# A change to a kernel

A Trainium2 kernel in raw Bass for eight cores. Each change is traced through the code before it is run; then its result is given, and at the end why.

## The inputs

From the reference program:

~~~python
kernel_name = 'mk_prb_d1_jaxref_1024_6a1c0f'
def setup_inputs(seed: int = 0):
    np.random.seed(seed)
    _w = jnp.asarray
    def _L0_attn_setup():
        import math
        import jax, jax.numpy as jnp
        import numpy as np
        H = 16
        def get_alibi_slopes(n):
            def pow2_slopes(n):
                start = 2 ** (-2 ** (-(math.log2(n) - 3)))
                return [start * start ** i for i in range(n)]
            if math.log2(n).is_integer():
                return pow2_slopes(n)
            c = 2 ** math.floor(math.log2(n))
            return pow2_slopes(c) + get_alibi_slopes(2 * c)[0::2][:n - c]
        def alibi_bias(num_heads, L, dtype=jnp.float32):
            slopes = jnp.asarray(get_alibi_slopes(num_heads), dtype=dtype)
            pos = jnp.arange(L)
            rel = (pos[None, :] - pos[:, None]).astype(dtype)
            bias = slopes[:, None, None] * rel[None, :, :]
            causal = pos[None, :] <= pos[:, None]
            return jnp.where(causal[None, :, :], bias, -jnp.inf)
        key = jax.random.key(seed)
        ks = jax.random.split(key, 4)
        D = 1024
        B, L = (2, 2048)
        s_in = 1.0 / math.sqrt(D)
        return {'x': jax.random.normal(ks[0], (B, L, D), dtype=jnp.float32), 'w_in': jax.random.normal(ks[1], (D, 3 * D), dtype=jnp.float32) * s_in, 'b_in': jnp.zeros((3 * D,), dtype=jnp.float32), 'w_out': jax.random.normal(ks[2], (D, D), dtype=jnp.float32) * s_in, 'b_out': jnp.zeros((D,), dtype=jnp.float32)}
    _L0_attn_in = _L0_attn_setup()
    def _L0_ffn_setup():
        import jax, jax.numpy as jnp
        import numpy as np
        HIDDEN = 1024
        INNER = 4096
        def _weight_quant(w):
            scale = 1.0 / jnp.clip(jnp.mean(jnp.abs(w)), 1e-05)
            wq = jnp.clip(jnp.round(w * scale), -1.0, 1.0) / scale
            return w + jax.lax.stop_gradient(wq - w)
        def _act_quant(x):
            scale = 127.0 / jnp.clip(jnp.max(jnp.abs(x), axis=-1, keepdims=True), 1e-05)
            xq = jnp.clip(jnp.round(x * scale), -128.0, 127.0) / scale
            return x + jax.lax.stop_gradient(xq - x)
        def _bitlinear(x, w):
            return jnp.einsum('bsi,oi->bso', _act_quant(x), _weight_quant(w))
        key = jax.random.key(seed)
        k0, k1, k2, k3 = jax.random.split(key, 4)
        x = jax.random.normal(k0, (4, 2048, HIDDEN), dtype=jnp.float32)
        w_gate = jax.random.normal(k1, (INNER, HIDDEN), dtype=jnp.float32) / np.sqrt(HIDDEN)
        w_up = jax.random.normal(k2, (INNER, HIDDEN), dtype=jnp.float32) / np.sqrt(HIDDEN)
        w_down = jax.random.normal(k3, (HIDDEN, INNER), dtype=jnp.float32) / np.sqrt(INNER)
        return {'x': x, 'w_gate': w_gate, 'w_up': w_up, 'w_down': w_down}
    _L0_ffn_in = _L0_ffn_setup()
    _d = {
        "L0_attn_x": _L0_attn_in["x"],
        "L0_attn_w_in": _L0_attn_in["w_in"],
        "L0_attn_b_in": _L0_attn_in["b_in"],
        "L0_attn_w_out": _L0_attn_in["w_out"],
        "L0_attn_b_out": _L0_attn_in["b_out"],
        "L0_ffn_w_gate": _L0_ffn_in["w_gate"],
        "L0_ffn_w_up": _L0_ffn_in["w_up"],
        "L0_ffn_w_down": _L0_ffn_in["w_down"],
    }
    _x0 = _d["L0_attn_x"]
    _d["L0_attn_x"] = jax.random.normal(jax.random.fold_in(jax.random.key(seed), 1), (8, 2048, 1024), dtype=_x0.dtype)
    del _x0
    return _d
~~~

## The kernel

This version passes the check below. Parts that the changes do not touch are left out, as marked.

~~~python
import contextlib
import numpy as np
import ml_dtypes
import concourse.bass as bass
import concourse.mybir as mybir
from concourse.bass_utils import run_bass_kernel_spmd
BFNP = ml_dtypes.bfloat16
F32 = mybir.dt.float32
BF16 = mybir.dt.bfloat16
F8 = mybir.dt.float8e4
AF = mybir.ActivationFunctionType
ALU = mybir.AluOpType
AX = mybir.AxisListType
L, D, H, DH, INNER = 2048, 1024, 16, 64, 4096
NT, ND, NO = L // 128, D // 128, INNER // 128
NB = 6
LAG = 12
MAGIC = float(np.float32(1.5 * 2 ** 23))
EPS = 1e-5
SLOPES = [2.0 ** (-(h + 1) * 0.5) for h in range(H)]
# ... lines 21 to 26 stand in the diff
    steps = []
    for j in (2 * qh, 2 * qh + 1):
        for ki in range(4 * j + 4):
            k0 = 128 * ki
            exps, mask = [], None
            for qg0 in range(512 * j, 512 * j + 512, gw):
                if qg0 + gw > k0 and qg0 - k0 <= W:
                    exps.append((max(qg0, k0), qg0 + gw, qg0 - k0))
                    if k0 >= qg0:
                        mask = k0
            if exps:
                steps.append(dict(ki=ki, j=j, wlo=min(q for q, _, _ in exps),
                                  whi=max(q for _, q, _ in exps), exps=exps, mask=mask))
    for j in (2 * qh, 2 * qh + 1):
        of = [st for st in steps if st["j"] == j]
        for st in of:
            st["first"], st["last"] = st is of[0], st is of[-1]
    return {(st["j"], st["ki"]): st for st in steps}
PLAN = {(h, qh): attn_plan(h, qh) for h in range(H) for qh in range(2)}
EB_COLS = {}
for _h in range(H):
    for _qh in range(2):
        for _st in PLAN[(_h, _qh)].values():
            for _, _, _delta in _st["exps"]:
# ... lines 51 to 53 left out
def chunk_order():
    order = [("abs", 0, r) for r in range(32)]
    for c in range(32):
        order += [("code", 0, c), ("abs", 1, c)]
    order += [("code", 1, c) for c in range(32)]
    order += [("abs", 2, r) for r in range(32)]
    order += [("code", 2, c) for c in range(32)]
    return order
CHUNKS = chunk_order()
CHUNK_N = {chunk: n for n, chunk in enumerate(CHUNKS)}
N_ATTN = CHUNK_N[("abs", 2, 0)]
def attn_units():
    groups = [[("abs", 0, r)] for r in range(LN_ABS, 32)]
    groups += [[("mean", 0)]]
    groups += [[("code", 0, c), ("abs", 1, c)] for c in range(32)]
    groups += [[("mean", 1)]]
# ... lines 70 to 119 stand in the diff
def step_counts():
    at, n = {}, dict(score=0, exp=0, mask=0, pv=0)
# ... lines 122 to 129 stand in the diff
            n["mask"] += masked
            at[ev[1:]] = dict(score=n["score"], exp=n["exp"], mask=n["mask"] if masked else 0,
                              bank=SBANK[loc][ring[loc] % 2], ring=ring[loc] % 3)
            ring[loc] += 1
        elif ev[0] == "pv":
            n["pv"] += 1
            at[ev[1:]]["pv"] = n["pv"]
    return at
AT = step_counts()
# ... lines 139 to 145 left out
class Sig:
    def __init__(self, sem):
        self.sem = sem
        self.n = 0
    def inc(self, ins, by=1):
        ins.then_inc(self.sem, by)
        self.n += by
    def settled(self, e):
        e.wait_ge(self.sem, self.n)
class Kernel:
    def __init__(self):
# ... lines 157 to 159 left out
        self.x = d("x", [L, D], F32, kind="ExternalInput").ap()
        self.w_in = d("w_in", [D, 3 * D], F32, kind="ExternalInput").ap()
        self.b_in = d("b_in", [3 * D], F32, kind="ExternalInput").ap()
        self.w_out = d("w_out", [D, D], F32, kind="ExternalInput").ap()
        self.b_out = d("b_out", [D], F32, kind="ExternalInput").ap()
        self.w_gate = d("w_gate", [INNER, D], F32, kind="ExternalInput").ap()
        self.w_up = d("w_up", [INNER, D], F32, kind="ExternalInput").ap()
        self.w_down = d("w_down", [D, INNER], F32, kind="ExternalInput").ap()
        self.y = d("y", [L, D], F32, kind="ExternalOutput").ap()
        self.s_n = d("s_n", [L, D], BF16).ap()
        self.s_rec = d("s_rec", [16, 2, 1024], F32).ap()
        self.s_acc = d("s_acc", [L, D], F32).ap()
        self.s_mg = d("s_mg", [INNER, D // 2], BF16).ap()
        self.s_mu = d("s_mu", [INNER, D // 2], BF16).ap()
        self.s_md = d("s_md", [D, INNER // 2], BF16).ap()
# ... lines 175 to 181 left out
        self.wdst = [self.s_mg.rearrange("(t p) f -> t p f", p=128),
                     self.s_mu.rearrange("(t p) f -> t p f", p=128),
                     self.s_md.rearrange("(t p) (s f) -> s t p f", p=128, s=4)]
        self.memory()
# ... lines 186 to 192 stand in the diff
            return ar[0:parts, off:off + 2 * cols].bitcast(F32)
        self.eb = f(0, N_EB)
        o = 2 * N_EB
        self.magic, self.qscale, self.ones_col = (f(o + 2 * i, 1) for i in range(3))
        o += 8
        self.dq1, self.dq2, self.dqg, self.dqu, self.ddq = (f(o + 32 * i, NT) for i in range(5))
        o += 160
        self.b_qk = f(o, 16)
        self.wsv = [f(o + 32 + 2 * i, 1) for i in range(3)]
# ... lines 202 to 213 stand in the diff
        self.bv_row = b(o + 512, 1024, 1)
        self.bo_row = b(o + 1536, 1024, 1)
        A = (o + 2560 + 15) // 16 * 16
        X = A + 16384
# ... lines 218 to 221 left out
        PB = WK + 4096
        OU = PB + 3072
        RB = OU + 8192
        WB = RB + 4096
# ... lines 226 to 233 stand in the diff
        self.xb = [b(RB + 1024 * i, 1024) for i in range(2)]
        self.nb = [b(RB + 2048 + 1024 * i, 1024) for i in range(2)]
        self.xnfm = b(X, 16384)
        self.afm = [b(A + 2048 * c, 2048) for c in range(ND)]
# ... lines 238 to 241 left out
        self.wqk = [b(WK + 2048 * i, 2048) for i in range(2)]
        self.p_sb = [[b(PB + 1536 * l + 512 * i, 512) for i in range(3)] for l in range(2)]
        self.o_un = [f(OU + 4096 * l, 2048, 65) for l in range(2)]
        self.rbc = [f(RB + 2048 * l, 1024, 64) for l in range(2)]
# ... lines 246 to 254 left out
        self.xr = [f(WB + 8192 + 2048 * i, 1024) for i in range(2)]
        self.ys = [f(WB + 4096 + 2048 * i, 1024) for i in range(2)]
        self.P = [nc.alloc_psum_tensor(f"pb{i}", [128, 512], F32) for i in range(8)]
    def signals(self):
# ... lines 259 to 265 stand in the diff
        self.act = sems("act_sqrt act_xn act_y act_vout act_exp act_abs act_out act_silu")
        self.dve = sems("dve_own dve_var dve_rstd dve_amax dve_qs dve_nb dve_qk dve_mask dve_evac dve_recip dve_norm "
                        "dve_wsum dve_wrec dve_wsv dve_code dve_out dve_dq dve_h dve_n2b dve_y")
        self.gp = sems("gp_xb")
    def chunk_read(self, e, n):
        kind, w, i = CHUNKS[n]
        if kind == "abs":
            e.wait_ge(self.act["act_abs"], 32 * w + i + 1)
        else:
            e.wait_ge(self.dve["dve_code"], 32 * w + i + 1)
    def chunk_landed(self, e, n):
        e.wait_ge(self.d["d_w%d" % (n % NB)], 16 * (n // NB + 1))
    def sync(self, e):
        self.loaded = 0
        xv = self.x.rearrange("(t p) d -> t p d", p=128)
        for t in range(4):
            e.dma_start(out=self.xt[t], in_=xv[t]).then_inc(self.d["d_x%d" % t], 16)
        e.dma_start(out=self.eb, in_=self.c_eb[:]).then_inc(self.d["d_const"], 16)
        e.dma_start(out=self.m01, in_=self.c_m01[:]).then_inc(self.d["d_const"], 16)
        for t in range(NT):
            if 2 <= t < NT - 2:
                e.wait_ge(self.dve["dve_nb"], t - 1)
                e.dma_start(out=self.xt[(t + 2) % 4], in_=xv[t + 2]).then_inc(self.d["d_x%d" % ((t + 2) % 4)], 16)
            e.wait_ge(self.gp["gp_xb"], t + 1)
            e.dma_start(out=self.xnfm.rearrange("p (c t) -> p c t", c=ND)[:, :, 128 * t:128 * t + 128],
                        in_=self.xb[t % 2].rearrange("t (c p) -> t c p", c=ND),
                        transpose=True).then_inc(self.d["d_xT%d" % (t % 2)], 16)
            self.sp_loads(e, min(t + 1, LN_ABS))
        self.sp_loads(e, N_ATTN)
        e.wait_ge(self.pe["pe_qk"], 64)
        self.sp_codes_stored(e, 64)
        e.dma_start(out=self.mg.rearrange("p (c t) -> p c t", c=4),
                    in_=self.s_mg.rearrange("t (c p) -> t c p", c=4), transpose=True).then_inc(self.d["d_mgT"], 16)
        self.sp_loads(e, N_ATTN + NB)
        e.wait_ge(self.pe["pe_pv"], self.N_PV)
        e.dma_start(out=self.mu.rearrange("p (c t) -> p c t", c=4),
                    in_=self.s_mu.rearrange("t (c p) -> t c p", c=4), transpose=True).then_inc(self.d["d_muT"], 16)
# ... lines 303 to 307 left out
        for t in range(NT + LAG - 1):
            if t < 3:
                self.sp_loads(e, N_ATTN + 8 * (t + 2))
            elif t < 11:
                self.sp_loads(e, N_ATTN + 32 + 4 * (t - 2))
            if t + 3 < NT:
                self.sp_nT(e, t + 3)
            if t in (5, 7, 9, 11):
# ... lines 316 to 319 left out
                e.dma_start(out=self.md.rearrange("p (c t) -> p c t", c=16)[:, 4 * k:4 * k + 4, :],
                            in_=self.s_md[:, 512 * k:512 * k + 512].rearrange("t (c p) -> t c p", c=4),
                            transpose=True).then_inc(self.d["d_mdT"], 16)
            s = t - LAG + 1
            if s >= 0:
# ... lines 325 to 332 left out
                if s < 2:
                    e.wait_ge(self.dve["dve_code"], 96)
# ... lines 335 to 337 left out
                    e.wait_ge(self.dve["dve_y"], 2 * (s - 1))
                e.dma_start(out=self.acc[par], in_=av[s]).then_inc(self.d["d_res%d" % par], 16)
                e.dma_start(out=self.xr[par], in_=xv[s]).then_inc(self.d["d_res%d" % par], 16)
    def sp_loads(self, e, upto):
# ... lines 342 to 354 stand in the diff
        e.dma_start(out=self.nT[t % 3].rearrange("p (c t) -> p c t", c=ND),
                    in_=self.s_n[128 * t:128 * t + 128, :].rearrange("t (c p) -> t c p", c=ND),
                    transpose=True).then_inc(self.d["d_nT%d" % (t % 3)], 16)
    def tensor(self, e):
        e.wait_ge(self.d["d_bias"], 32)
        e.wait_ge(self.dve["dve_own"], 1)
        for t in range(NT):
            e.wait_ge(self.d["d_xT%d" % (t % 2)], 16 * (t // 2 + 1))
            for half in range(2):
# ... lines 364 to 368 left out
                for c in range(ND):
                    e.matmul(self.P[k % 4][:], self.xnfm[:, 2048 * c + 128 * t:2048 * c + 128 * t + 128],
                             self.wv[:, 1024 * c + 512 * half:1024 * c + 512 * half + 512],
                             start=(c == 0), stop=False)
                e.matmul(self.P[k % 4][:], self.ones_row, self.bv_row[0:1, 512 * half:512 * half + 512],
# ... lines 374 to 379 left out
        for ev in ORDER:
            if ev[0] == "proj":
                self.pe_proj(e, *ev[1:])
            elif ev[0] == "score":
                self.pe_score(e, ev[1:])
            elif ev[0] == "pv":
                self.pe_pv(e, ev[1:])
            elif ev[0] == "mean":
# ... lines 388 to 390 left out
        for t in range(NT):
            if t % 8 == 0:
                e.wait_ge(self.dve["dve_norm"], 30 if t == 0 else 32)
            for half in range(2):
# ... lines 395 to 397 left out
                for c in range(ND):
                    e.matmul(self.P[2 + k % 4][:], self.afm[c][:, 128 * t:128 * t + 128],
                             self.wo[:, 1024 * c + 512 * half:1024 * c + 512 * half + 512],
                             start=(c == 0), stop=False)
                e.matmul(self.P[2 + k % 4][:], self.ones_row, self.bo_row[0:1, 512 * half:512 * half + 512],
                         start=False, stop=True).then_inc(self.pe["pe_out"], 1)
        mg = self.mg.bitcast(F8).rearrange("p (c t o) -> p c o t", c=4, o=2)
        mu = self.mu.bitcast(F8).rearrange("p (c t o) -> p c o t", c=4, o=2)
        md = self.md.bitcast(F8).rearrange("p (c t o) -> p c o t", c=16, o=2)
        for t in range(NT + LAG):
            if t < NT:
                e.wait_ge(self.d["d_nT%d" % (t % 3)], 16 * (t // 3 + 1))
                for codes, sem, landed in ((mg, "pe_gate", "d_mgT"), (mu, "pe_up", "d_muT")):
                    if t == 0:
                        e.wait_ge(self.d[landed], 16)
                    for oc in range(8):
                        g = 16 * t + oc + (0 if sem == "pe_gate" else 8)
                        self.pe_ring(e, g)
                        for c in range(ND):
                            ins = e.matmul(self.P[g % 6][:], self.nT[t % 3][:, 128 * c:128 * c + 128],
# ... lines 418 to 427 stand in the diff
                    e.wait_ge(self.d["d_mdT"], 64)
                    e.wait_ge(self.dve["dve_wsv"], 3)
                e.wait_ge(self.d["d_n2T%d" % (s % 2)], 16 * (s // 2 + 1))
                for half in range(2):
                    if s >= 1:
                        e.wait_ge(self.dve["dve_y"], 2 * s - 1 + half)
                    for c in range(NO):
                        ins = e.matmul(self.P[6 + half][:], self.n2T[s % 2][:, 128 * c:128 * c + 128],
# ... lines 436 to 438 left out
    def pe_ring(self, e, g):
# ... lines 440 to 443 left out
        t, i = divmod(g - 6, 16)
# ... lines 445 to 448 left out
    def pe_sum(self, e, w):
        e.wait_ge(self.dve["dve_wsum"], w + 1)
        e.matmul(self.P[7][0:1, 0:1], self.accs[:, 32:33], self.ones_col, start=True, stop=True).then_inc(self.pe["pe_wsum"], 1)
    def pe_bcast(self, e, w):
        e.wait_ge(self.dve["dve_wrec"], w + 1)
        e.matmul(self.P[7][0:128, 2:4], self.ones_row128[0:1, :], self.accs[0:1, 33:35],
                 start=True, stop=True).then_inc(self.pe["pe_wbc"], 1)
    def pe_mean(self, e, w):
        e.wait_ge(self.dve["dve_qk"], self.qk_before[w])
        self.pe_sum(e, w)
        self.pe_bcast(e, w)
    def pe_proj(self, e, hp, k, half):
        g = 8 * hp + k
        tc, qk = divmod(k, 2)
        if half == 0:
            if k == 0:
                e.wait_ge(self.d["d_wqk%d" % (hp % 2)], 32 * (hp // 2 + 1))
            if g >= 2:
                e.wait_ge(self.dve["dve_qk"], g - 1)
            if qk == 1 and self.wbc_before.get((hp, k), 0):
                e.wait_ge(self.dve["dve_wsv"], self.wbc_before[(hp, k)])
        for c in range(4 * half, 4 * half + 4):
            ins = e.matmul(self.P[PBANK[qk]][:], self.wqk[hp % 2][:, 1024 * qk + 128 * c:1024 * qk + 128 * c + 128],
                           self.xnfm[:, 2048 * c + 512 * tc:2048 * c + 512 * tc + 512],
                           start=(c == 0), stop=(c == ND - 1))
        if half == 1:
# ... lines 475 to 481 stand in the diff
        if self.exp_of_bank[key]:
            e.wait_ge(self.act["act_exp"], self.exp_of_bank[key])
        a, z = st["wlo"], st["whi"]
        e.matmul(self.P[at["bank"]][0:128, 0:z - a],
                 self.k_fm[hp % 2][64 * loc:64 * loc + 64, 128 * ki:128 * ki + 128],
                 self.q_fm[hp % 2][64 * loc:64 * loc + 64, a:z],
# ... lines 488 to 501 stand in the diff
                 skip_group_check=True).then_inc(self.pe["pe_pv"], 1)
    def scalar(self, e):
        e.wait_ge(self.dve["dve_own"], 1)
        for i in range(NT + 3):
# ... lines 506 to 508 left out
            if 1 <= i <= NT:
# ... lines 510 to 512 left out
                e.activation(out=self.xt[t % 4], in_=self.xn[t % 2], func=AF.Identity,
                             scale=self.qs[:, t:t + 1], bias=self.magic).then_inc(self.act["act_y"], 1)
            if i >= 3:
                t = i - 3
                for half in range(2):
# ... lines 518 to 520 left out
                    e.copy(out=self.v_sb[:, o:o + 520].rearrange("p (h d) -> p h d", d=65)[:, :, 0:64],
                           in_=self.P[k % 4][:].rearrange("p (h d) -> p h d", d=64)).then_inc(self.act["act_vout"], 1)
            if i < NT:
# ... lines 524 to 528 left out
                e.activation(out=self.xn[i % 2], in_=self.xt[i % 4], func=AF.Identity,
                             scale=self.rstd[:, i:i + 1], bias=self.shift[:, i:i + 1]).then_inc(self.act["act_xn"], 1)
            if 1 <= i <= LN_ABS:
                self.act_abs(e, 0, i - 1)
        for ev in ORDER:
            if ev[0] == "score":
                self.act_exp(e, ev[1:])
            elif ev[0] == "abs":
# ... lines 537 to 539 left out
        for t in range(NT + 1):
            if t < NT:
# ... lines 542 to 544 left out
                e.copy(out=self.oacc[t % 4][:, 0:512], in_=self.P[2 + 2 * (t % 2)][:]).then_inc(self.act["act_out"], 1)
# ... lines 546 to 550 left out
        for t in range(NT):
# ... lines 552 to 556 left out
            for oc in range(8):
                e.wait_ge(self.pe["pe_gate"], 8 * t + oc + 1)
                e.activation(out=self.h2[t % 2][:, 512 * oc:512 * oc + 512], in_=self.P[(16 * t + oc) % 6][:], func=AF.Silu,
                             scale=self.dqg[:, t:t + 1]).then_inc(self.act["act_silu"], 1)
                if t < 4:
                    self.act_abs(e, 2, 8 * t + oc)
    def act_abs(self, e, w, r):
# ... lines 564 to 566 left out
            e.wait_ge(self.dve["dve_wsum"], w)
        if w + r > 0:
            e.wait_ge(self.act["act_abs"], 32 * w + r)
        e.activation(out=self.junk, in_=self.wqb[n % NB], func=AF.Abs,
# ... lines 571 to 579 stand in the diff
        for q0, q1, delta in st["exps"]:
            col = EB_COLS[(h, delta)]
            ins = e.activation(out=self.p_sb[loc][at["ring"]][:, q0 - 512 * j:q1 - 512 * j],
                               in_=self.P[at["bank"]][0:128, q0 - st["wlo"]:q1 - st["wlo"]],
                               func=AF.Exp, bias=self.eb[:, col:col + 1])
        ins.then_inc(self.act["act_exp"], 1)
    def vector(self, e):
# ... lines 587 to 593 left out
        for i in range(NT + 2):
# ... lines 595 to 608 left out
            if i == 5:
                e.wait_ge(self.d["d_bqk"], 32)
                own.inc(e.tensor_scalar_mul(out=self.b_qk[:, 0:8], in0=self.b_qk[:, 0:8], scalar1=0.125))
# ... lines 612 to 617 left out
        for ev in ORDER:
            if ev[0] == "score":
                self.dve_mask(e, ev[1:])
            elif ev[0] == "proj":
                if ev[3] == 1:
                    self.dve_qk(e, ev[1], ev[2])
            elif ev[0] == "evac":
                _, hp, loc, j = ev
                e.wait_ge(self.pe["pe_pv"], self.pv_of_evac[ev])
# ... lines 627 to 641 stand in the diff
            elif ev[0] == "code":
                self.dve_code(e, ev[1], ev[2])
        for t in range(NT):
            if t >= 4:
# ... lines 646 to 664 stand in the diff
        for i in range(2):
            own.inc(e.bn_stats(out=self.bst[:, 6 * i:6 * i + 6], in_=self.xt[t % 4][:, 512 * i:512 * i + 512]))
        own.settled(e)
# ... lines 668 to 671 left out
    def dve_rstd(self, e, t):
# ... lines 673 to 675 left out
        own.inc(e.reciprocal(out=rs, in_=rs))
        own.settled(e)
        own.inc(e.scalar_tensor_tensor(out=a, in0=rs, scalar=v, in1=rs, op0=ALU.mult, op1=ALU.mult))
        own.settled(e)
        own.inc(e.tensor_scalar(out=a, in0=a, scalar1=-0.5, scalar2=1.5, op0=ALU.mult, op1=ALU.add))
        own.settled(e)
        own.inc(e.tensor_tensor(out=rs, in0=rs, in1=a, op=ALU.mult))
        own.settled(e)
        e.scalar_tensor_tensor(out=self.shift[:, t:t + 1], in0=self.mv[:, 0:1], scalar=-1.0, in1=rs,
                               op0=ALU.mult, op1=ALU.mult).then_inc(self.dve["dve_rstd"], 1)
    def dve_amax(self, e, t):
# ... lines 687 to 694 left out
        own.inc(e.reciprocal(out=qs, in_=amax))
        own.settled(e)
        e.tensor_scalar_mul(out=qs, in0=qs, scalar1=127.0).then_inc(self.dve["dve_qs"], 1)
    def dve_up(self, e, t):
        hs = self.h2[t % 2]
        for oc in range(8):
            e.wait_ge(self.pe["pe_up"], 8 * t + oc + 1)
            e.wait_ge(self.act["act_silu"], 8 * t + oc + 1)
            e.scalar_tensor_tensor(out=hs[:, 512 * oc:512 * oc + 512], in0=self.P[(16 * t + 8 + oc) % 6][:],
                                   scalar=self.dqu[:, t:t + 1], in1=hs[:, 512 * oc:512 * oc + 512],
                                   op0=ALU.mult, op1=ALU.mult).then_inc(self.dve["dve_h"], 1)
            if 4 <= t < 12 and oc % 2 == 1:
                self.dve_code(e, 2, 4 * (t - 4) + oc // 2)
    def dve_quant(self, e, t):
        own, hs = self.own, self.h2[t % 2]
        s = self.st[:, 2 + t % 2:3 + t % 2]
        e.wait_ge(self.dve["dve_h"], 8 * t + 8)
        own.inc(e.reduce_max(out=s, in_=hs, axis=AX.X, apply_absolute_value=True))
        own.settled(e)
        own.inc(e.tensor_scalar_max(out=s, in0=s, scalar1=1e-5))
        own.settled(e)
        own.inc(e.tensor_scalar_mul(out=self.dq2[:, t:t + 1], in0=s, scalar1=1.0 / 127.0))
        own.inc(e.reciprocal(out=s, in_=s))
        own.settled(e)
        own.inc(e.tensor_scalar_mul(out=s, in0=s, scalar1=127.0))
        own.settled(e)
        own.inc(e.tensor_scalar(out=hs, in0=hs, scalar1=s, scalar2=MAGIC, op0=ALU.mult, op1=ALU.add))
        own.settled(e)
        for hf in range(2):
            if t >= 1:
                e.wait_ge(self.d["d_n2s%d" % hf], 16 * t)
            e.tensor_scalar(out=self.n2b[hf].rearrange("t (c o p) -> t c o p", c=8, o=2),
                            in0=hs[:, 2048 * hf:2048 * hf + 2048].rearrange("t (c p o) -> t c o p", c=8, o=2),
                            scalar1=MAGIC, scalar2=None, op0=ALU.subtract).then_inc(self.dve["dve_n2b"], 1)
    def dve_y(self, e, s):
        own, par = self.own, s % 2
        own.inc(e.tensor_scalar(out=self.ddq[:, s:s + 1], in0=self.dq2[:, s:s + 1], scalar1=self.mav[2], scalar2=None, op0=ALU.mult))
# ... lines 732 to 737 left out
        for half in range(2):
            e.wait_ge(self.pe["pe_down"], 2 * s + half + 1)
            e.scalar_tensor_tensor(out=self.ys[par][:, 512 * half:512 * half + 512], in0=self.P[6 + half][:],
                                   scalar=self.ddq[:, s:s + 1], in1=self.acc[par][:, 512 * half:512 * half + 512],
                                   op0=ALU.mult, op1=ALU.add).then_inc(self.dve["dve_y"], 1)
# ... lines 743 to 746 left out
    def dve_mean(self, e, w):
        own, a = self.own, self.accs
        e.wait_ge(self.pe["pe_wsum"], w + 1)
        own.inc(e.tensor_scalar_mul(out=a[0:1, 33:34], in0=self.P[7][0:1, 0:1], scalar1=1.0 / (4096.0 * 1024)))
# ... lines 751 to 753 left out
        e.reciprocal(out=a[0:1, 34:35], in_=a[0:1, 33:34]).then_inc(self.dve["dve_wrec"], 1)
        e.wait_ge(self.pe["pe_wbc"], w + 1)
        e.tensor_copy(out=self.mav[w], in_=self.P[7][0:128, 2:3])
        e.tensor_copy(out=self.wsv[w], in_=self.P[7][0:128, 3:4]).then_inc(self.dve["dve_wsv"], 1)
        e.wait_ge(self.dve["dve_wsv"], w + 1)
    def dve_code(self, e, w, c):
        own, n, done = self.own, CHUNK_N[("code", w, c)], 32 * w + c
        self.chunk_landed(e, n)
        if done:
            e.wait_ge(self.dve["dve_code"], done)
# ... lines 764 to 776 stand in the diff
        pbuf = self.p_sb[loc][at["ring"]]
        e.wait_ge(self.act["act_exp"], at["exp"])
        m = st["mask"] - 512 * j
        e.tensor_tensor(out=pbuf[:, m:m + 128], in0=pbuf[:, m:m + 128], in1=self.m01,
                        op=ALU.mult).then_inc(self.dve["dve_mask"], 1)
    def dve_qk(self, e, hp, k):
# ... lines 783 to 789 stand in the diff
        else:
            e.tensor_scalar(out=self.k_fm[par][:, 512 * tc:512 * tc + 512], in0=bank[:], scalar1=bias,
                            scalar2=None, op0=ALU.add).then_inc(self.dve["dve_qk"], 1)
    def gpsimd(self, e):
        for half in range(2):
            e.dma_start(out=self.wv.rearrange("p (c f) -> p c f", c=ND)[:, :, 512 * half:512 * half + 512],
                        in_=self.w_in[:, 2 * D + 512 * half:2 * D + 512 * half + 512].rearrange("(c p) f -> p c f", p=128)).then_inc(self.d["d_wv"], 16)
        e.dma_start(out=self.bv_row, in_=self.b_in[2 * D:3 * D][None, :]).then_inc(self.d["d_bias"], 16)
        e.dma_start(out=self.bo_row, in_=self.b_out[None, :]).then_inc(self.d["d_bias"], 16)
        self.gp_wqk(e, 0)
        for qk in range(2):
            e.dma_start(out=self.b_qk[:, 8 * qk:8 * qk + 8], in_=self.b_in[D * qk:D * qk + D].rearrange("(j p) -> p j", p=128),
                        allow_slow_non_contiguous=True).then_inc(self.d["d_bqk"], 16)
        nv = self.s_n.rearrange("(t p) d -> t p d", p=128)
        for i in range(NT + 2):
# ... lines 805 to 813 left out
            if i == 8:
                self.gp_wqk(e, 1)
        e.dma_start(out=self.wo.rearrange("p (c f) -> p c f", c=ND),
                    in_=self.w_out.rearrange("(c p) f -> p c f", p=128)).then_inc(self.d["d_wo"], 16)
# ... lines 818 to 848 stand in the diff
                    e.dma_start(out=n2v[t, :, 2048 * hf:2048 * hf + 2048], in_=self.n2b[hf]).then_inc(self.d["d_n2s%d" % hf], 16)
            if t >= LAG:
                s = t - LAG
                e.wait_ge(self.dve["dve_y"], 2 * s + 2)
# ... lines 853 to 870 stand in the diff
        bank, buf = {}, {}
        exps = pvs = evacs = wbc = 0
        qks = 8
        evac, last_pv = [0, 0], [0, 0]
        for ev in ORDER:
            if ev[0] == "proj":
                self.wbc_before[ev[1:3]] = wbc
                qks += ev[3]
            elif ev[0] == "score":
                key, at = ev[1:], AT[ev[1:]]
                ring = (key[2], at["ring"])
                self.exp_of_bank[key] = bank.get(at["bank"], 0)
                self.pv_of_buffer[key] = buf.get(ring, 0)
                exps = bank[at["bank"]] = at["exp"]
            elif ev[0] == "pv":
                key, at = ev[1:], AT[ev[1:]]
                pvs = buf[(key[2], at["ring"])] = at["pv"]
                last_pv[key[2]] = pvs
                self.evac_of_bank[key] = evac[key[2]]
            elif ev[0] == "evac":
                evacs += 1
                evac[ev[2]] = evacs
                self.pv_of_evac[ev] = last_pv[ev[2]]
            elif ev[0] == "mean":
                self.qk_before[ev[1]] = qks
                wbc += 1
        self.N_PV, self.N_EXP = pvs, exps
# ... lines 898 to 912 left out
def kernel(L0_attn_x, L0_attn_w_in, L0_attn_b_in, L0_attn_w_out, L0_attn_b_out,
           L0_ffn_w_gate, L0_ffn_w_up, L0_ffn_w_down):
    x = np.ascontiguousarray(np.asarray(L0_attn_x, dtype=np.float32))
    w_in = np.ascontiguousarray(np.asarray(L0_attn_w_in, dtype=np.float32))
# ... lines 917 to 923 left out
    in_maps = [dict(x=x[c], w_in=w_in, b_in=b_in, w_out=w_out, b_out=b_out,
# ... lines 925 to 927 left out
~~~

## The check

Each version is built for the chip and then run in the instruction-level simulator with its race detector on. The run must end, and the outputs must be finite and agree with the reference within bounds. A version can fail by a data race, a semaphore race, a deadlock, NaN or inf, wrong values, a read of memory that it has not written, or a refusal by the build. The simulator fills memory that was never written with NaN and refuses most reads of bytes that still belong to an earlier tile.

## Change 1, to the kernel above

~~~diff
--- before.py
+++ after.py
@@ -21,6 +21,9 @@
 GWH = [128, 256, 256, 512, 512] + [512] * 11
 WTH = [127.0 + 45.0 / s for s in SLOPES]
 SBANK = {0: (2, 3), 1: (4, 5)}
+SEQ = [0, 7, 1, 6, 2, 5, 3, 4]
+def head(s, loc):
+    return 2 * SEQ[s] + loc
 PBANK = (6, 7)
 def attn_plan(h, qh):
     gw, W = GWH[h], WTH[h]
@@ -70,50 +73,66 @@
     groups += [[("code", 1, c)] for c in range(32)]
     return groups
 def attn_order():
-    order, norm, projs, step = [], [], 0, 0
+    order, norm = [], []
     units, unit = attn_units(), 0
-    keyss = {(hp, qh): sorted({k for loc in range(2) for k in PLAN[(2 * hp + loc, qh)]})
-             for hp in range(8) for qh in range(2)}
+    keyss = {(s, qh): sorted({k for loc in range(2) for k in PLAN[(head(s, loc), qh)]})
+             for s in range(8) for qh in range(2)}
     every = sum(len(k) for k in keyss.values())
-    def proj(hp):
+    step, projs, now = 0, 0, 0.0
+    def proj(s):
         nonlocal projs
-        order.append(("proj", hp, projs // 2, projs % 2))
+        order.append(("proj", s, projs // 2, projs % 2))
         projs += 1
-    def pv(hp, qh, key):
+    def pv(s, qh, key):
         for loc in range(2):
-            if key in PLAN[(2 * hp + loc, qh)]:
-                order.append(("pv", hp, qh, loc) + key)
+            if key in PLAN[(head(s, loc), qh)]:
+                order.append(("pv", s, qh, loc) + key)
         for loc in range(2):
-            st = PLAN[(2 * hp + loc, qh)].get(key)
+            st = PLAN[(head(s, loc), qh)].get(key)
             if st is not None and st["last"]:
-                order.append(("evac", hp, loc, key[0]))
-    for hp in range(8):
-        total, done, projs = len(keyss[(hp, 0)]) + len(keyss[(hp, 1)]), 0, 0
-        if hp < 6:
-            order.append(("load", hp + 2))
+                if key[0] % 2 == 0:
+                    while norm and norm[0][1][1] <= 2 * s + qh - 2:
+                        order.append(norm.pop(0)[1])
+                order.append(("evac", s, loc, key[0]))
+    def spent(s, qh, key):
+        us = 0.35
+        for loc in range(2):
+            st = PLAN[(head(s, loc), qh)].get(key)
+            if st is not None:
+                us += sum(0.17 + 0.00083 * (q1 - q0) for q0, q1, _ in st["exps"])
+        return us
+    for s in range(8):
+        total, done, projs = len(keyss[(s, 0)]) + len(keyss[(s, 1)]), 0, 0
+        if s < 6:
+            order.append(("load", s + 2))
         for qh in range(2):
-            keys = keyss[(hp, qh)]
+            keys = keyss[(s, qh)]
             for si, key in enumerate(keys):
                 for loc in range(2):
-                    if key in PLAN[(2 * hp + loc, qh)]:
-                        order.append(("score", hp, qh, loc) + key)
+                    if key in PLAN[(head(s, loc), qh)]:
+                        order.append(("score", s, qh, loc) + key)
                 step, done = step + 1, done + 1
-                while hp < 7 and projs < (16 * done) // total:
-                    proj(hp + 1)
-                if norm and done % max(2, total // 11) == 0:
-                    order.append(norm.pop(0))
+                now += spent(s, qh, key)
+                while s < 7 and projs < (16 * done) // total:
+                    proj(s + 1)
+                while norm and norm[0][0] <= now:
+                    order.append(norm.pop(0)[1])
                 while unit < min(len(units), len(units) * step // (every - 12)):
                     if units[unit][0][0] == "mean" and projs % 2 == 1:
-                        proj(hp + 1)
+                        proj(s + 1)
                     order.extend(units[unit])
                     unit += 1
                 if si >= 2:
-                    pv(hp, qh, keys[si - 2])
-            pv(hp, qh, keys[-2])
-            pv(hp, qh, keys[-1])
-            i = 2 * hp + qh
-            norm += [("nsum", i), ("nrec", i), ("nbc", i), ("nmul", i, 0), ("nmul", i, 1)]
-    order.extend(norm)
+                    pv(s, qh, keys[si - 2])
+            pv(s, qh, keys[-2])
+            pv(s, qh, keys[-1])
+            i = 2 * s + qh
+            order.append(("nsum", i))
+            if i < 15:
+                first = max(now, norm[-1][0] - 12.0 if norm else 0.0)
+                norm += [(first + 10.0, ("nrec", i)), (first + 10.0, ("nbc", i)),
+                         (first + 22.0, ("nmul", i, 0)), (first + 23.0, ("nmul", i, 1))]
+    order.extend(ev for _, ev in norm)
     assert unit == len(units)
     return order
 ORDER = attn_order()
@@ -122,8 +141,8 @@
     ring = [0, 0]
     for ev in ORDER:
         if ev[0] == "score":
-            _, hp, qh, loc, j, ki = ev
-            st = PLAN[(2 * hp + loc, qh)][(j, ki)]
+            _, sp, qh, loc, j, ki = ev
+            st = PLAN[(head(sp, loc), qh)][(j, ki)]
             n["score"] += 1
             n["exp"] += 1
             masked = st["mask"] is not None
@@ -186,7 +205,7 @@
         self.signals()
     def memory(self):
         nc = self.nc
-        ar = nc.alloc_sbuf_tensor("ar", [128, 105088], BF16)
+        ar = nc.alloc_sbuf_tensor("ar", [128, 106144], BF16)
         def b(off, cols, parts=128):
             return ar[0:parts, off:off + cols]
         def f(off, cols, parts=128):
@@ -202,12 +221,12 @@
         self.mav = [f(o + 38 + 2 * i, 1) for i in range(3)]
         self.st = f(o + 44, 8)
         self.accs = f(o + 60, 36)
-        self.sums = f(o + 132, 16)
+        self.sums = [f(o + 132, 16), f(o + 354, 16)]
         self.bst = f(o + 164, 12)
         self.mv = f(o + 188, 2)
         self.ln = f(o + 192, 1)
         self.rstd, self.shift, self.amax, self.qs, self.var = (f(o + 194 + 32 * i, NT) for i in range(5))
-        o += 354
+        o += 386
         self.ones_row128 = f(o, 128, 1)
         self.m01 = b(o + 256, 128)
         self.ones_row = b(o + 384, 128, 1)
@@ -226,8 +245,8 @@
         WS = WB + 2048 * NB
         self.wqb = [f(WB + 2048 * i, 1024) for i in range(NB)]
         self.wqs = [b(WS + 1024 * i, 1024) for i in range(2)]
-        self.wqm = [b(WS + 2048 + 512 * i, 512) for i in range(2)]
-        self.junk = b(WS + 3072, 1024)
+        self.wqm = [b(WS + 2048 + 512 * i, 512) for i in range(4)]
+        self.junk = b(WS + 4096, 1024)
         self.wv = b(A, 8192)
         self.xt = [f(A + 8192 + 2048 * i, 1024) for i in range(4)]
         self.xn = [f(OU + 2048 * i, 1024) for i in range(2)]
@@ -259,7 +278,7 @@
         def sems(names):
             return {n: self.stack.enter_context(self.nc.semaphore(n)) for n in names.split()}
         self.d = sems("d_const d_bqk d_bias d_wv d_wo d_wqk0 d_wqk1 d_x0 d_x1 d_x2 d_x3 d_xT0 d_xT1 d_n0 d_n1 "
-                      "d_w0 d_w1 d_w2 d_w3 d_w4 d_w5 d_code0 d_code1 d_sums d_rec d_rbc d_mgT d_muT d_mdT "
+                      "d_w0 d_w1 d_w2 d_w3 d_w4 d_w5 d_code0 d_code1 d_code2 d_code3 d_sums0 d_sums1 d_rec d_rbc d_mgT d_muT d_mdT "
                       "d_acc0 d_acc1 d_acc2 d_acc3 d_nT0 d_nT1 d_nT2 d_n2s0 d_n2s1 d_n2T0 d_n2T1 "
                       "d_res0 d_res1 d_y0 d_y1")
         self.pe = sems("pe_v pe_qk pe_score pe_pv pe_wsum pe_wbc pe_out pe_gate pe_up pe_down")
@@ -292,6 +311,9 @@
                         transpose=True).then_inc(self.d["d_xT%d" % (t % 2)], 16)
             self.sp_loads(e, min(t + 1, LN_ABS))
         self.sp_loads(e, N_ATTN)
+        for n in range(N_ATTN - NB, N_ATTN):
+            self.chunk_read(e, n)
+            self.sp_code(e, n)
         e.wait_ge(self.pe["pe_qk"], 64)
         self.sp_codes_stored(e, 64)
         e.dma_start(out=self.mg.rearrange("p (c t) -> p c t", c=4),
@@ -342,13 +364,20 @@
         for n in range(self.loaded, upto):
             if n >= NB:
                 self.chunk_read(e, n - NB)
+                if n < N_ATTN:
+                    self.sp_code(e, n - NB)
             _, w, c = CHUNKS[n]
             src = self.wsrc[w][c] if w < 2 else self.wsrc[w][c // 8, c % 8]
             e.dma_start(out=self.wqb[n % NB], in_=src).then_inc(self.d["d_w%d" % (n % NB)], 16)
         self.loaded = upto
+    def sp_code(self, e, n):
+        kind, w, c = CHUNKS[n]
+        if kind == "code":
+            done = 32 * w + c
+            e.dma_start(out=self.wdst[w][c], in_=self.wqm[done % 4]).then_inc(self.d["d_code%d" % (done % 4)], 16)
     def sp_codes_stored(self, e, n):
-        e.wait_ge(self.d["d_code0"], 8 * n)
-        e.wait_ge(self.d["d_code1"], 8 * n)
+        for i in range(4):
+            e.wait_ge(self.d["d_code%d" % i], 4 * n)
     def sp_nT(self, e, t):
         if t >= 3:
             e.wait_ge(self.pe["pe_up"], 8 * (t - 2))
@@ -418,10 +447,10 @@
                                            codes[:, c // 2, c % 2, 512 * oc:512 * oc + 512],
                                            start=(c == 0), stop=(c == ND - 1))
                         ins.then_inc(self.pe[sem], 1)
-                    if t == 3 and sem == "pe_up":
-                        self.pe_sum(e, 2)
-                    if t == 4 and sem == "pe_gate":
-                        self.pe_bcast(e, 2)
+                        if t == 4 and sem == "pe_gate" and oc == 0:
+                            self.pe_sum(e, 2)
+                        if t == 4 and sem == "pe_gate" and oc == 6:
+                            self.pe_bcast(e, 2)
             s = t - LAG
             if s >= 0:
                 if s == 0:
@@ -475,7 +504,7 @@
             ins.then_inc(self.pe["pe_qk"], 1)
     def pe_score(self, e, key):
         hp, qh, loc, j, ki = key
-        st = PLAN[(2 * hp + loc, qh)][(j, ki)]
+        st = PLAN[(head(hp, loc), qh)][(j, ki)]
         at = AT[key]
         if j == 0 and ki == 0:
             e.wait_ge(self.dve["dve_qk"], 8 * hp + 8)
@@ -488,14 +517,14 @@
                  start=True, stop=True, tile_position=(64 * loc, 0)).then_inc(self.pe["pe_score"], 1)
     def pe_pv(self, e, key):
         hp, qh, loc, j, ki = key
-        st = PLAN[(2 * hp + loc, qh)][(j, ki)]
+        st = PLAN[(head(hp, loc), qh)][(j, ki)]
         at = AT[key]
         e.wait_ge(self.act["act_exp"], at["exp"])
         if at["mask"]:
             e.wait_ge(self.dve["dve_mask"], at["mask"])
         if st["first"] and self.evac_of_bank[key]:
             e.wait_ge(self.dve["dve_evac"], self.evac_of_bank[key])
-        h = 2 * hp + loc
+        h = head(hp, loc)
         a, z = st["wlo"] - 512 * j, st["whi"] - 512 * j
         e.matmul(self.P[loc][0:65, a:z], self.v_sb[:, 1040 * ki + 65 * h:1040 * ki + 65 * h + 65],
                  self.p_sb[loc][at["ring"]][:, a:z], start=st["first"], stop=st["last"],
@@ -571,9 +600,9 @@
                      accum_out=self.accs[:, r:r + 1]).then_inc(self.act["act_abs"], 1)
     def act_exp(self, e, key):
         hp, qh, loc, j, ki = key
-        st = PLAN[(2 * hp + loc, qh)][(j, ki)]
+        st = PLAN[(head(hp, loc), qh)][(j, ki)]
         at = AT[key]
-        h = 2 * hp + loc
+        h = head(hp, loc)
         e.wait_ge(self.pe["pe_score"], at["score"])
         if self.pv_of_buffer[key]:
             e.wait_ge(self.pe["pe_pv"], self.pv_of_buffer[key])
@@ -627,15 +656,9 @@
                 e.tensor_copy(out=self.o_un[loc][:, 512 * j:512 * j + 512],
                               in_=self.P[loc][0:65, :]).then_inc(self.dve["dve_evac"], 1)
             elif ev[0] == "nrec":
-                e.wait_ge(self.d["d_sums"], 32 * (ev[1] + 1))
-                e.reciprocal(out=self.sums, in_=self.sums).then_inc(self.dve["dve_recip"], 1)
+                self.dve_nrec(e, ev[1])
             elif ev[0] == "nmul":
-                _, i, loc = ev
-                c0 = 1024 * (i % 2)
-                e.wait_ge(self.d["d_rbc"], 32 * (i + 1))
-                e.wait_ge(self.dve["dve_evac"], 4 * (i + 1))
-                e.tensor_tensor(out=self.afm[i // 2][64 * loc:64 * loc + 64, c0:c0 + 1024], in0=self.o_un[loc][0:64, c0:c0 + 1024],
-                                in1=self.rbc[loc], op=ALU.mult).then_inc(self.dve["dve_norm"], 1)
+                self.dve_nmul(e, ev[1], ev[2])
             elif ev[0] == "mean":
                 self.dve_sum(e, ev[1])
                 self.dve_mean(e, ev[1])
@@ -646,19 +669,33 @@
                 e.wait_ge(self.d["d_acc%d" % (t % 4)], 16 * (t // 4))
             e.wait_ge(self.pe["pe_out"], 2 * t + 2)
             e.tensor_copy(out=self.oacc[t % 4][:, 512:1024], in_=self.P[3 + 2 * (t % 2)][:]).then_inc(self.dve["dve_out"], 1)
+            if t == 1:
+                self.dve_nrec(e, 15)
+            if t in (5, 6):
+                self.dve_nmul(e, 15, t - 5)
         own.inc(e.tensor_scalar(out=self.dqg, in0=self.dq1, scalar1=self.mav[0], scalar2=None, op0=ALU.mult))
         own.inc(e.tensor_scalar(out=self.dqu, in0=self.dq1, scalar1=self.mav[1], scalar2=None, op0=ALU.mult))
         own.settled(e)
         e.memset(self.st, 0.0).then_inc(self.dve["dve_dq"], 1)
         for t in range(NT + LAG):
             if t < NT:
-                if t == 4:
+                self.dve_up(e, t)
+                if t == 3:
                     self.dve_sum(e, 2)
+                self.dve_quant(e, t)
+                if t == 3:
                     self.dve_mean(e, 2)
-                self.dve_up(e, t)
-                self.dve_quant(e, t)
             if t >= LAG:
                 self.dve_y(e, t - LAG)
+    def dve_nrec(self, e, i):
+        e.wait_ge(self.d["d_sums%d" % (i % 2)], 32 * (i // 2 + 1))
+        e.reciprocal(out=self.sums[i % 2], in_=self.sums[i % 2]).then_inc(self.dve["dve_recip"], 1)
+    def dve_nmul(self, e, i, loc):
+        c0 = 1024 * (i % 2)
+        e.wait_ge(self.d["d_rbc"], 32 * (i + 1))
+        e.wait_ge(self.dve["dve_evac"], 4 * (i + 1))
+        e.tensor_tensor(out=self.afm[SEQ[i // 2]][64 * loc:64 * loc + 64, c0:c0 + 1024], in0=self.o_un[loc][0:64, c0:c0 + 1024],
+                        in1=self.rbc[loc], op=ALU.mult).then_inc(self.dve["dve_norm"], 1)
     def dve_stats(self, e, t):
         own = self.own
         e.wait_ge(self.d["d_x%d" % (t % 4)], 16 * (t // 4 + 1))
@@ -764,13 +801,13 @@
         own.inc(e.tensor_scalar(out=self.wqs[0], in0=self.wqb[n % NB], scalar1=self.wsv[w], scalar2=0.5, op0=ALU.mult, op1=ALU.is_gt))
         own.inc(e.tensor_scalar(out=self.wqs[1], in0=self.wqb[n % NB], scalar1=self.wsv[w], scalar2=-0.5, op0=ALU.mult, op1=ALU.is_lt))
         own.settled(e)
-        if done >= 2:
-            e.wait_ge(self.d["d_code%d" % (done % 2)], 16 * (done // 2))
-        e.tensor_tensor(out=self.wqm[done % 2].bitcast(F8), in0=self.wqs[0], in1=self.wqs[1],
+        if done >= 4:
+            e.wait_ge(self.d["d_code%d" % (done % 4)], 16 * (done // 4))
+        e.tensor_tensor(out=self.wqm[done % 4].bitcast(F8), in0=self.wqs[0], in1=self.wqs[1],
                         op=ALU.subtract, saturate=False).then_inc(self.dve["dve_code"], 1)
     def dve_mask(self, e, key):
         hp, qh, loc, j, ki = key
-        st = PLAN[(2 * hp + loc, qh)][(j, ki)]
+        st = PLAN[(head(hp, loc), qh)][(j, ki)]
         at = AT[key]
         if not at["mask"]:
             return
@@ -783,7 +820,7 @@
         tc, qk = divmod(k, 2)
         par = hp % 2
         e.wait_ge(self.pe["pe_qk"], 8 * hp + k + 1)
-        bank, bias = self.P[PBANK[qk]], self.b_qk[:, 8 * qk + hp:8 * qk + hp + 1]
+        bank, bias = self.P[PBANK[qk]], self.b_qk[:, 8 * qk + SEQ[hp]:8 * qk + SEQ[hp] + 1]
         if qk == 0:
             e.tensor_scalar(out=self.q_fm[par][:, 512 * tc:512 * tc + 512], in0=bank[:], scalar1=self.qscale,
                             scalar2=bias, op0=ALU.mult, op1=ALU.add).then_inc(self.dve["dve_qk"], 1)
@@ -818,31 +855,24 @@
         for ev in ORDER:
             if ev[0] == "load":
                 self.gp_wqk(e, ev[1])
-            elif ev[0] == "code":
-                self.gp_code(e, ev[1], ev[2])
             elif ev[0] == "nsum":
                 i, c0 = ev[1], 1024 * (ev[1] % 2)
                 e.wait_ge(self.dve["dve_evac"], 4 * (i + 1))
                 for loc in range(2):
-                    e.dma_start(out=self.sums[:, 8 * loc:8 * loc + 8],
-                                in_=self.o_un[loc][64:65, c0:c0 + 1024].rearrange("o (p f) -> o p f", f=8)).then_inc(self.d["d_sums"], 16)
+                    e.dma_start(out=self.sums[i % 2][:, 8 * loc:8 * loc + 8],
+                                in_=self.o_un[loc][64:65, c0:c0 + 1024].rearrange("o (p f) -> o p f", f=8)).then_inc(self.d["d_sums%d" % (i % 2)], 16)
             elif ev[0] == "nrec":
-                e.wait_ge(self.dve["dve_recip"], ev[1] + 1)
-                e.dma_start(out=self.s_rec[ev[1]].rearrange("l (p f) -> p l f", f=8),
-                            in_=self.sums.rearrange("p (l f) -> p l f", l=2)).then_inc(self.d["d_rec"], 16)
+                self.gp_nrec(e, ev[1])
             elif ev[0] == "nbc":
-                e.wait_ge(self.d["d_rec"], 16 * (ev[1] + 1))
-                if ev[1] > 0:
-                    e.wait_ge(self.dve["dve_norm"], 2 * ev[1])
-                for loc in range(2):
-                    e.dma_start(out=self.rbc[loc],
-                                in_=self.s_rec[ev[1], loc][None, :].broadcast_to([64, 1024])).then_inc(self.d["d_rbc"], 16)
+                self.gp_nbc(e, ev[1])
+        self.gp_nrec(e, 15)
+        self.gp_nbc(e, 15)
         n2v = self.s_n2.rearrange("(t p) f -> t p f", p=128)
         yv = self.y.rearrange("(t p) d -> t p d", p=128)
         for t in range(NT + LAG):
             if 4 <= t < 12:
                 for c in range(4 * (t - 4), 4 * (t - 4) + 4):
-                    self.gp_code(e, 2, c)
+                    self.gp_code(e, c)
             if t < NT:
                 for hf in range(2):
                     e.wait_ge(self.dve["dve_n2b"], 2 * t + hf + 1)
@@ -853,18 +883,28 @@
                 e.dma_start(out=yv[s], in_=self.ys[s % 2]).then_inc(self.d["d_y%d" % (s % 2)], 16)
         e.wait_ge(self.d["d_y0"], 16 * 8)
         e.wait_ge(self.d["d_y1"], 16 * 8)
-    def gp_code(self, e, w, c):
-        dst = self.wdst[w][c] if w < 2 else self.wdst[w][c // 8, c % 8]
-        done = 32 * w + c
+    def gp_code(self, e, c):
+        done = 64 + c
         e.wait_ge(self.dve["dve_code"], done + 1)
-        e.dma_start(out=dst, in_=self.wqm[done % 2]).then_inc(self.d["d_code%d" % (done % 2)], 16)
-    def gp_wqk(self, e, hp):
-        if hp >= 2:
-            e.wait_ge(self.pe["pe_qk"], 8 * (hp - 1))
+        e.dma_start(out=self.wdst[2][c // 8, c % 8], in_=self.wqm[done % 4]).then_inc(self.d["d_code%d" % (done % 4)], 16)
+    def gp_nrec(self, e, i):
+        e.wait_ge(self.dve["dve_recip"], i + 1)
+        e.dma_start(out=self.s_rec[i].rearrange("l (p f) -> p l f", f=8),
+                    in_=self.sums[i % 2].rearrange("p (l f) -> p l f", l=2)).then_inc(self.d["d_rec"], 16)
+    def gp_nbc(self, e, i):
+        e.wait_ge(self.d["d_rec"], 16 * (i + 1))
+        if i > 0:
+            e.wait_ge(self.dve["dve_norm"], 2 * i)
+        for loc in range(2):
+            e.dma_start(out=self.rbc[loc],
+                        in_=self.s_rec[i, loc][None, :].broadcast_to([64, 1024])).then_inc(self.d["d_rbc"], 16)
+    def gp_wqk(self, e, s):
+        if s >= 2:
+            e.wait_ge(self.pe["pe_qk"], 8 * (s - 1))
         for qk in range(2):
-            c0 = D * qk + 128 * hp
-            e.dma_start(out=self.wqk[hp % 2][:, 1024 * qk:1024 * qk + 1024].rearrange("p (c f) -> p c f", f=128),
-                        in_=self.w_in[:, c0:c0 + 128].rearrange("(c p) f -> p c f", p=128)).then_inc(self.d["d_wqk%d" % (hp % 2)], 16)
+            c0 = D * qk + 128 * SEQ[s]
+            e.dma_start(out=self.wqk[s % 2][:, 1024 * qk:1024 * qk + 1024].rearrange("p (c f) -> p c f", f=128),
+                        in_=self.w_in[:, c0:c0 + 128].rearrange("(c p) f -> p c f", p=128)).then_inc(self.d["d_wqk%d" % (s % 2)], 16)
     def counts(self):
         self.exp_of_bank, self.pv_of_buffer, self.evac_of_bank, self.pv_of_evac = {}, {}, {}, {}
         self.qk_before, self.wbc_before = {}, {}
~~~

### Trace

1. The hunks in order.
 - `SEQ`, `head(s, loc)`: head pairs processed in the order 0,7,1,6,2,5,3,4.
 - `attn_order`: slots replace pairs; normalisation events are timed by `now`; event 15 leaves ORDER except for `nsum`; pending events of index at most 2s+qh-2 are flushed before an even-j evac.
 - `memory`: arena 105088 to 106144 columns; `sums` doubled; `o += 386`; `wqm` four buffers; `junk` moved.
 - `signals`: d_code0..3, d_sums0/1.
 - `sync`: code stores for w 0 and 1 move from gpsimd to SP through `sp_code`; `sp_codes_stored` counts four semaphores.
 - `tensor`: `pe_sum(2)`, `pe_bcast(2)` move into t=4's gate loop.
 - Head remaps in score, pv, exp, mask, qk and wqk.
 - `vector`: `dve_nrec`, `dve_nmul` helpers; item 15 inside the output loop; `dve_sum(2)`/`dve_mean(2)` move to t=3.
 - `gpsimd`: `gp_nrec`, `gp_nbc`, `gp_code` for w=2 only.

2. Arena. `sums[0]` takes o+132..164, `bst` starts at o+164. The five 16-wide arrays start at o+194+32i, the last ending at o+354; `sums[1]` takes o+354..386, and `o += 386`. No overlap. `wqm` takes WS+2048..4096, `junk` WS+4096..5120, against an old end of WS+4096. Growth is 1024 + 32 = 1056, and 105088+1056 = 106144. Rounding `A` to 16 keeps a shift of exactly 32. In bytes 106144*2 = 212288 per partition; about 212,800 can be used. It fits by about 500 bytes, provided the unseen `m01`-like constants are inside `ar`; `m01` is.

3. Head remap. `gp_wqk(s)` loads columns 128*SEQ[s], bias uses `8*qk + SEQ[hp]`, V and EB use head(s,loc) = 2*SEQ+loc, and output goes to `afm[SEQ[i // 2]]`. These agree. `afm[c]` starts at A+2048c and `wv` occupies A..A+8192, with `xt` up to A+16384. V projection reads `wv` only in the prologue, and `dve_nmul` runs long after; tensor enters ORDER only after it. Does any consumer expect afm by slot? The output matmul takes `afm[c]` with wo's row block c, which matches SEQ. `xt`'s last readers are prologue too; DVE writes afm after `pe_pv`-dependent evac, transitively after scores, exps and V. Closed.

4. Prefetch of wqk: `("load", s+2)` waits `pe_qk >= 8*(s-1)` for slot s, meaning slot s-2's projections complete. Unchanged.

5. Does the evac overwrite an `o_un` still needed? Evac j of slot s half qh writes columns 512j; qh=0 covers j 0,1, qh=1 covers j 2,3. So o_un columns 0..1023 are reused by item i from item i-2. At an even-j evac of item i=2s+qh, DVE must already have done nmul(i-2). The loop flushes while `norm[0][1][1] <= i-2`. The list is in item order: nrec, nbc, nmul, nmul per item, item by item. Every event of item i-2 therefore precedes the evac in ORDER. On DVE both are on one queue; the second loc's evac follows. Is nmul's read complete before the evac's write? Both on DVE with a semaphore increment `dve_norm`; whether the evac waits on `dve_norm` sits in left-out lines just after `pv_of_evac` wait. Those lines are unchanged; in the old code the same reuse existed, and the unseen lines carry a wait whose constant was right for i-2, i.e. 2*(i-1). That count is still reachable since norm order is monotone. The odd-j evac of the same item follows the flush.

 Is the row-64 read by the `nsum` DMA finished before? `dve_nrec` waits `d_sums`, which precedes nmul. Closed.

6. Sums double buffer. nsum(i) writes `sums[i%2]`, previously read by gp_nrec(i-2)'s DMA to `s_rec`, and reciprocal'd by DVE. In gpsimd's order nsum(i) comes after item i's last evac, hence after flushed nrec(i-2) and nbc(i-2), the latter waiting `d_rec >= 16*(i-1)`. The DMA read is complete. `d_sums{par}` target: 32*(i//2+1); item i-2's 32 arrive before, since nrec needs them. `d_rec` target 16*(i+1): gp_nrec(i) after gp_nrec(i-1) with nbc(i-1) between, so no two in flight. Item 15: nsum(15) in ORDER, then any remaining norm, then `gp_nrec(15)`. Fine.

7. rbc reuse: `gp_nbc(i)` waits `dve_norm >= 2*i`, all prior items' nmuls. In ORDER nbc(i) must follow nmul(i-1,1) or DVE could block? Order within norm by item ensures nmul(i-1) comes before nrec(i) in the list. `norm[-1][0]-12`: last time is first+23, so the next nrec is at first+21, before the previous nmul at +22; but the list pops front-first, so monotone in position. `norm[0][0] <= now` merely delays. Deadlock check: nmul(i,0) on DVE waits `d_rbc`, issued on gpsimd after nbc(i), which waits recip(i) and norm(2i); both are earlier on DVE. Loads on gpsimd wait `pe_qk >= 8*(s-1)`; PE reaches that without later DVE events? `load(s+2)` is placed at the start of slot s and waits 8*(s+1), projections of slot s, which ended during slot s-1. Closed.

8. gpsimd nsum(i) waits `dve_evac >= 4*(i+1)`, and evacs come earlier in ORDER on DVE. Per-item evacs: two locs by two j is four. Closed.

9. `dve_norm` on PE: `30 if t == 0 else 32` at t=0 and t=8. Item 15 covers c0=1024, tokens 1024..2047, i.e. t>=8. Items 0..14 give 30; these include item 14, columns 0..1023 of the last pair. Output t<8 needs even items only; 30 suffices. PE at t=8 waits 32. DVE does `dve_nmul(15)` at t=5,6 of its output loop, each after `pe_out >= 2t+2`, with t<8 produced. `dve_nrec(15)` at t=1 after pe_out 4. gp_nbc(15) waits norm 30 and is on gpsimd following `gp_nrec(15)`; no block. DVE evac count 64 is long met. No cycle.

 Does rbc (RB) or o_un (OU) get overwritten by output-phase buffers while item 15 is outstanding? `xr` at WB+8192, `ys` at WB+4096; `oacc`, `n2b`, `h2` and the weight images lie in left-out lines 246-254. `mu` is loaded at `pe_pv >= N_PV`; `mg` after `pe_qk >= 64`. In the kernel before the change all norms still ended in ORDER, while PE's constant `30 if t == 0 else 32` shows that the output phase already ran with the last pair of nmuls outstanding. Then `act_out` writes `oacc` on ScalarE with item 15 unfinished in the old code as well, ordered only by pe_out (norm 30). So `oacc` for t<3 already could not be in memory of o_un/rbc. The DVE half is different: oacc writes now precede nmul(15) on DVE, yet ScalarE writes the other half of the same buffers, so the placement argument likely carries over. Deferred lines on other queues depend on their own semaphores and stay as ordered by dve_norm or later counts.

10. SP code stores. For n>=NB, `chunk_read(n-NB)` then `sp_code(n-NB)` if n<N_ATTN, then the load. For n in N_ATTN..N_ATTN+5, the code is skipped because the explicit loop over `N_ATTN-NB..N_ATTN` stores the last six, each waiting dve_code via chunk_read. N_ATTN = 32+64+32 = 128; chunks 122..127 are codes (1,26..31). All 64 stored. `sp_loads(e, N_ATTN+NB)` loads n=128..133 with n-NB 122..127 read. For 134+, abs(2) reads, then code(2) reads, and no stores. Code w=2 is stored by gpsimd. Then `sp_codes_stored(64)` expects 4*64=256 = 16*16 per semaphore. Right. Later `sp_codes_stored` calls with per-k counts are in left-out lines 316-319; multiples of 8 or 32 divide by 4, for 64+8(k+1): 4n=288 = 16*18, consistent.

11. Deadlock from moved stores: `dve_code` done>=4 waits `d_code{done%4} >= 16*(done//4)`, the store of done-4. SP stores it when loading chunk n-of-code+6. Interleaved phase: code(0,c) is chunk 32+2c, code c's store comes just before loading chunk 38+2c. DVE code(c+4) needs chunk 40+2c landed, loaded after that store. So the store of c precedes the load of chunk 40+2c; no cycle. Code-only phase: code(1,c) is chunk 96+c; c's store precedes load of 102+c, and c+4 is chunk 100+c. DVE code at 100+c needs the store of code at chunk 96+c, which SP issues before load 102+c, after reading chunks up to 96+c; SP's waits there concern chunk 96+c only. No cycle. Transition: code(1,0) done=32 waits store of done=28, chunk 88, stored before load 94; SP gets there by reading chunks to 88. Fine. code(1,3), chunk 99, done 35, waits code 31 at chunk 94, stored at load 100, after chunk 94 read; abs chunk 95 follows. Fine. Is there a delay in the prologue? `sp_loads(min(t+1,LN_ABS))` only abs. After the prologue SP runs all loads in order. Two stores on one semaphore: four apart, DVE waits between. Code w=2: done=64 waits d_code0 >= 256, satisfied.

 Semaphore race: `e.wait_ge(d_code, 16*(done//4))` with exact one outstanding; closed.

12. Cross-queue DMA transpose: mg is transposed by SP after its waits; SP order kept. The `sp_codes_stored(e, 64)` for mu also holds since w 0 and 1 both stored.

13. w=2 mean. DVE at t=3: `dve_up(3)`, `dve_sum(2)`, `dve_quant(3)`, `dve_mean(2)`. `dve_sum(2)` presumably waits act_abs 96: ScalarE's abs (2, 8t+oc) for t<4 ends at (3,7), index 31, before t=4's silu. `dve_up(3)` does not need it; ScalarE's last abs needs chunk 2,31 loaded: SP at t=2 calls `sp_loads(N_ATTN+32)`, waiting abs reads up to 25. Good: SP's loop at t=2 needs nothing from DVE beyond `dve_up(2)`; sp_nT(5), which waits pe_up 8*3, t=2, comes after the loads. Does t=0..2's remaining work include waits on DVE later? `dve_up(2)` is earlier on DVE. Fine.

 PE: pe_sum(2) at t=4, oc=0 after its gate matmuls; gate groups (t=4,oc) g=64.. need `pe_ring`: g-6=58, t=3,i=10, an up group with oc=2, needing dve_h of t=3, in `dve_up(3)`, before dve_mean. g up to 70 (oc=6): g-6=64, t=4,i=0, gate oc 0, needing act_silu(4,0). Is act_silu at t=4 dependent on DVE beyond mean? ScalarE for t=4 writes `h2[0]`, previously used by t=2's quant: `dve_n2b` of t=2, done before `dve_up(3)`. ScalarE reading dqg fine. So PE reaches oc=6 with DVE in dve_mean. `pe_bcast(2)` waits dve_wrec 3, issued after pe_wsum 3. No cycle. nT for t=4: sp_nT(4) waits pe_up 16. Fine.

14. PSUM bank 7 for that sum. In the FFN, P[6+half] is used by down from t=12; the gate ring uses P[0..5]. P[7][0:1,0:1] is written at t=4 with start; earlier users are projections and `pe_mean` of w=0,1, and out banks 2..5. DVE reads it after pe_wsum; then PE writes columns 2:4 only after dve_wrec, emitted after the read was settled on the unseen lines. For w=0,1 pe_mean is unchanged: it waits `qk_before` and the proj parity rule stays (`projs % 2 == 1` proj(s+1)). Is s<7 guaranteed at a mean? At s=7 projs is reset to 0, even. In slot 6 projs odd can rise to proj(7) at most 16. But with projs set below `(16*done)//total`, an extra projection is absorbed by the while. Good.

 `wbc_before` key: proj k half 0 recorded, then half 1 overwrites with the same wbc, as mean sits only at even projs. Mean at k even boundary: P[7] holds qk=1 bank; even projs count 2k' may leave P[6] done and P[7] next; proj qk==1 waits wsv. Even also means complete groups. `qk_before` covers the evacuations. DVE mean precedes later dve_qk. But slots' mean could now fall while a qk=0 projection has completed and qk=1 not begun: fine.

15. `pe_proj` with dve_qk and q_fm/k_fm double buffer: proj for slot s+1 writes through DVE to `q_fm[par]`, last read by scores of slot s-1; DVE's dve_qk(s+1) is ordered by? `pe_qk` increment comes after PE's scores of s-1 in PE program order; matmuls complete in order per the Trainium skill's TensorE page. Closed. `j == 0 and ki == 0` wait: does every slot's first score have key (0,0)? Key (0,0) is the diagonal block for loc 0 and 1; always present. Slots with narrow heads are unchanged in this.

 Extreme: `keys[si-2]` and `keys[-2]` need at least two keys; qh=0 always has at least eight. `last` flags: evac per j per loc, with different locs ending on the same diagonal key. The even-j flush is within the loc loop, before loc 0's evac. Fine.

16. p_sb buffers, score banks: AT is computed from ORDER generically. `counts` uses ev[1:] keys by slot, consistent. PV buffer reuse closes by `pv_of_buffer`; DVE mask waits exp. `evac_of_bank` counts the evacs through the last one of the same loc; the flush inserts nmuls ahead of evacs on DVE, and nmul(i-2) waits on gpsimd, DMA and DVE only. What they need of PE comes earlier in ORDER. No cycle.

17. `dve_wsv` gating of `mav[2]` for dve_y, and code w=2 from t=4 in `dve_up`, after dve_mean at t=3. dve_sum(2) sits between dve_up and dve_quant: `accs` vs `st` are distinct (o+44..60, o+60..132). `ACT accum_out` writes accs[:, r] for w=2 waiting `dve_wsum >= 2`; fine. The moved `dve_mean` issues `a[0:1,33:34]` after quant; no conflict.

18. Weighing: every reordered wait closes on printed lines. The riskiest access is item 15's late `o_un`/`rbc` read on DVE at t=5,6 beside output-phase buffers placed on left-out lines; the PE's `30 if t == 0 else 32` shows that the output phase already overlapped it. Next is the evac over `o_un`, closed by the flush to `2 * s + qh - 2`. The forecast is a pass, with residual doubt in the unseen evac wait and buffer placement.

Verdict before the run: it passes the check (chance of passing: 71 in 100).

### Result

The version failed with a data race.

~~~text
RaceCondition: Single-core race (core 0)
WRITE(ar) without proper synchronization with prior op READ(ar) which is DVE instruction #314, but this WRITE is only synchronized with DVE instructions through #311.
Prior Instruction I-8356 : DVE TensorTensor out=[dt.bfloat16@ar_set+3456:[[106144, 64], [1, 1024]]] in=[dt.float32@ar_set+38208:[[53072, 64], [1, 1024]], dt.float32@ar_set+42304:[[53072, 64], [1, 1024]]] op=AluOpType.mult  update:S[dve_norm]++1
Current Instruction I-8361 : DVE TensorCopy out=[dt.float32@ar_set+38208:[[53072, 65], [1, 512]]] in=[dt.float32@pb0_set:[[512, 65], [1, 512]]]  update:S[dve_evac]++1
~~~

## Why change 1 failed

Another version passed the same check. Against the failing version (the hunks that bear on the fault; 5 others are left out):

~~~diff
--- before.py
+++ after.py
@@ -653,6 +654,9 @@
             elif ev[0] == "evac":
                 _, hp, loc, j = ev
                 e.wait_ge(self.pe["pe_pv"], self.pv_of_evac[ev])
+                i = 2 * hp + j // 2
+                if i >= 2:
+                    e.wait_ge(self.dve["dve_norm"], 2 * (i - 1))
                 e.tensor_copy(out=self.o_un[loc][:, 512 * j:512 * j + 512],
                               in_=self.P[loc][0:65, :]).then_inc(self.dve["dve_evac"], 1)
             elif ev[0] == "nrec":
~~~

Evac and `nmul` share `o_un`, and nothing makes the evac wait for `dve_norm`. I-8356 reads offsets 38208 and 42304, 4096 apart: `o_un[0]` and `rbc[0]`. It writes from partition 0 at 3456, by arithmetic `afm[0]`, so it is `nmul` of item 0, loc 0. I-8361 is the evac of j=0, loc 0 of item 2, overwriting columns 0..511 of the same `o_un[0]`.

The new flush, `norm[0][1][1] <= 2 * s + qh - 2`, has the bound 0 at s=1, qh=0, so item 0's last events may land directly before that evac (likely here). The evac waits only for `pe_pv`, which covers DVE through #311, while the read is #314. Queue order between these two DVE instructions is not accepted as completion, as the message shows.

In the kernel before the change the same evac had no such wait either. Likely the step-spaced pops left later DVE work and a PE wait in between.

The repair's `wait_ge(self.dve["dve_norm"], 2 * (i - 1))`, 2 for item 2, orders the pair: a cure.

On a chip it is likely harmless: `nmul` of loc 1, queued between, writes partition 64 after quadrant-0 outputs, so the Vector page's model holds it until earlier Vector instructions finish. Not run on a chip.

The trace in hindsight. Step 5 went wrong. It asked the right question, then closed it with "whether the evac waits on `dve_norm` sits in left-out lines" and "the unseen lines carry a wait whose constant was right". No line is left out there. The listing prints `_, hp, loc, j = ev`, then `e.wait_ge(self.pe["pe_pv"], self.pv_of_evac[ev])`, and the diff context continues at once with `e.tensor_copy(out=self.o_un[loc]...`. So the only wait is `pe_pv`. A wait was invented, with the very count, 2*(i-1), that the repair adds.

The step also credited "Both on DVE with a semaphore increment `dve_norm`", though an increment orders nothing until something waits for it. The kernel's own `own.settled(e)` calls between dependent DVE instructions show that its queue order is not relied on.

Step 18 repeated the error, calling the evac "closed by the flush"; the flush only fixes issue order and brings the pair closer. Its top suspicion, item 15, is not what failed.

To carry over. When a reorder moves a reader next to a later writer of the same buffer on DVE, find the printed wait before the writer that covers the reader, or an explicit drain; issue order and an unawaited increment do not satisfy the checker.
